# Moving one more small table into the on-chip one-hot lookup, with scratch buffers folded into the product buffer and a single reused output row

A Trainium2 kernel in raw Bass, reviewed for correctness before it was run.

## The reference

~~~python
import numpy as np
import jax
import jax.numpy as jnp
def _softmax(x, axis=-1):
    return jax.nn.softmax(x, axis=axis)
def _gelu(x):
    return jax.nn.gelu(x, approximate=True)
def _silu(x):
    return jax.nn.silu(x)
def _sigmoid(x):
    return jax.nn.sigmoid(x)
def _layernorm(x, axis=-1, eps=1e-05):
    m = jnp.mean(x, axis=axis, keepdims=True)
    v = jnp.var(x, axis=axis, keepdims=True)
    return (x - m) / jnp.sqrt(v + eps)
def _scatter_add(tgt, idx, src, axis=0):
    return tgt.at[idx].add(src)
def _segment_sum(src, seg, n):
    return jax.ops.segment_sum(src, seg, n)
kernel_name = 'mk_dlrm_tower_d1_rec_r8_5a7e67'
def setup_inputs(seed: int=0):
    np.random.seed(seed)
    _w = jnp.asarray
    def _rec_inputs():
        import jax
        import jax.numpy as jnp
        _tk = jax.random.key(seed)
        dense_ctx = jax.random.normal(jax.random.fold_in(_tk, 190), (2048, 16), jnp.float32)
        ids = jnp.stack([jax.random.randint(jax.random.fold_in(_tk, 200 + f), (2048,), 0, v, jnp.int32) for f, v in enumerate([1000, 12500, 125000, 1000, 1000, 1000, 1000, 1000, 1250, 125000, 1250, 1250, 12500, 125000, 1250, 125000, 125000, 1000, 1000, 12500, 1250, 1250, 1000, 1250, 12500, 12500, 1000, 1250, 12500, 12500, 125000, 1000])], axis=1)
        tbl_0 = 0.05 * jax.random.normal(jax.random.fold_in(_tk, 500 + 0), (1000, 16), jnp.float32)
        tbl_1 = 0.05 * jax.random.normal(jax.random.fold_in(_tk, 500 + 1), (12500, 16), jnp.float32)
        tbl_2 = 0.05 * jax.random.normal(jax.random.fold_in(_tk, 500 + 2), (125000, 16), jnp.float32)
        tbl_3 = 0.05 * jax.random.normal(jax.random.fold_in(_tk, 500 + 3), (1000, 16), jnp.float32)
        tbl_4 = 0.05 * jax.random.normal(jax.random.fold_in(_tk, 500 + 4), (1000, 16), jnp.float32)
        tbl_5 = 0.05 * jax.random.normal(jax.random.fold_in(_tk, 500 + 5), (1000, 16), jnp.float32)
        tbl_6 = 0.05 * jax.random.normal(jax.random.fold_in(_tk, 500 + 6), (1000, 16), jnp.float32)
        tbl_7 = 0.05 * jax.random.normal(jax.random.fold_in(_tk, 500 + 7), (1000, 16), jnp.float32)
        tbl_8 = 0.05 * jax.random.normal(jax.random.fold_in(_tk, 500 + 8), (1250, 16), jnp.float32)
        tbl_9 = 0.05 * jax.random.normal(jax.random.fold_in(_tk, 500 + 9), (125000, 16), jnp.float32)
        tbl_10 = 0.05 * jax.random.normal(jax.random.fold_in(_tk, 500 + 10), (1250, 16), jnp.float32)
        tbl_11 = 0.05 * jax.random.normal(jax.random.fold_in(_tk, 500 + 11), (1250, 16), jnp.float32)
        tbl_12 = 0.05 * jax.random.normal(jax.random.fold_in(_tk, 500 + 12), (12500, 16), jnp.float32)
        tbl_13 = 0.05 * jax.random.normal(jax.random.fold_in(_tk, 500 + 13), (125000, 16), jnp.float32)
        tbl_14 = 0.05 * jax.random.normal(jax.random.fold_in(_tk, 500 + 14), (1250, 16), jnp.float32)
        tbl_15 = 0.05 * jax.random.normal(jax.random.fold_in(_tk, 500 + 15), (125000, 16), jnp.float32)
        tbl_16 = 0.05 * jax.random.normal(jax.random.fold_in(_tk, 500 + 16), (125000, 16), jnp.float32)
        tbl_17 = 0.05 * jax.random.normal(jax.random.fold_in(_tk, 500 + 17), (1000, 16), jnp.float32)
        tbl_18 = 0.05 * jax.random.normal(jax.random.fold_in(_tk, 500 + 18), (1000, 16), jnp.float32)
        tbl_19 = 0.05 * jax.random.normal(jax.random.fold_in(_tk, 500 + 19), (12500, 16), jnp.float32)
        tbl_20 = 0.05 * jax.random.normal(jax.random.fold_in(_tk, 500 + 20), (1250, 16), jnp.float32)
        tbl_21 = 0.05 * jax.random.normal(jax.random.fold_in(_tk, 500 + 21), (1250, 16), jnp.float32)
        tbl_22 = 0.05 * jax.random.normal(jax.random.fold_in(_tk, 500 + 22), (1000, 16), jnp.float32)
        tbl_23 = 0.05 * jax.random.normal(jax.random.fold_in(_tk, 500 + 23), (1250, 16), jnp.float32)
        tbl_24 = 0.05 * jax.random.normal(jax.random.fold_in(_tk, 500 + 24), (12500, 16), jnp.float32)
        tbl_25 = 0.05 * jax.random.normal(jax.random.fold_in(_tk, 500 + 25), (12500, 16), jnp.float32)
        tbl_26 = 0.05 * jax.random.normal(jax.random.fold_in(_tk, 500 + 26), (1000, 16), jnp.float32)
        tbl_27 = 0.05 * jax.random.normal(jax.random.fold_in(_tk, 500 + 27), (1250, 16), jnp.float32)
        tbl_28 = 0.05 * jax.random.normal(jax.random.fold_in(_tk, 500 + 28), (12500, 16), jnp.float32)
        tbl_29 = 0.05 * jax.random.normal(jax.random.fold_in(_tk, 500 + 29), (12500, 16), jnp.float32)
        tbl_30 = 0.05 * jax.random.normal(jax.random.fold_in(_tk, 500 + 30), (125000, 16), jnp.float32)
        tbl_31 = 0.05 * jax.random.normal(jax.random.fold_in(_tk, 500 + 31), (1000, 16), jnp.float32)
        _rk = jax.random.fold_in(_tk, 7)
        W_top1 = 0.0441942 * jax.random.normal(jax.random.fold_in(_tk, 801), (512, 512), jnp.float32)
        W_top2 = 0.0441942 * jax.random.normal(jax.random.fold_in(_tk, 802), (512, 256), jnp.float32)
        W_top3 = 0.0625 * jax.random.normal(jax.random.fold_in(_tk, 803), (256, 1), jnp.float32)
        b_top1 = jnp.zeros((512,), jnp.float32)
        b_top2 = jnp.zeros((256,), jnp.float32)
        return (dense_ctx, ids, tbl_0, tbl_1, tbl_2, tbl_3, tbl_4, tbl_5, tbl_6, tbl_7, tbl_8, tbl_9, tbl_10, tbl_11, tbl_12, tbl_13, tbl_14, tbl_15, tbl_16, tbl_17, tbl_18, tbl_19, tbl_20, tbl_21, tbl_22, tbl_23, tbl_24, tbl_25, tbl_26, tbl_27, tbl_28, tbl_29, tbl_30, tbl_31, W_top1, b_top1, W_top2, b_top2, W_top3)
    dense_ctx, ids, tbl_0, tbl_1, tbl_2, tbl_3, tbl_4, tbl_5, tbl_6, tbl_7, tbl_8, tbl_9, tbl_10, tbl_11, tbl_12, tbl_13, tbl_14, tbl_15, tbl_16, tbl_17, tbl_18, tbl_19, tbl_20, tbl_21, tbl_22, tbl_23, tbl_24, tbl_25, tbl_26, tbl_27, tbl_28, tbl_29, tbl_30, tbl_31, W_top1, b_top1, W_top2, b_top2, W_top3 = _rec_inputs()
    def _L0_rec_setup():
        import jax, jax.numpy as jnp
        import numpy as np
        def _pair_indices(num_fields: int):
            row, col = ([], [])
            for i in range(num_fields - 1):
                for j in range(i + 1, num_fields):
                    row.append(i)
                    col.append(j)
            return (np.asarray(row, dtype=np.int32), np.asarray(col, dtype=np.int32))
        key = jax.random.key(seed)
        B, F, D = (2048, 32, 16)
        x = jax.random.normal(key, (B, F, D), dtype=jnp.float32)
        return {'x': x}
    _L0_rec_all = _L0_rec_setup()
    _L0_rec_in = {k: v for k, v in _L0_rec_all.items() if k in ()}
    del _L0_rec_all
    return {'dense_ctx': dense_ctx, 'ids': ids, 'tbl_0': tbl_0, 'tbl_1': tbl_1, 'tbl_2': tbl_2, 'tbl_3': tbl_3, 'tbl_4': tbl_4, 'tbl_5': tbl_5, 'tbl_6': tbl_6, 'tbl_7': tbl_7, 'tbl_8': tbl_8, 'tbl_9': tbl_9, 'tbl_10': tbl_10, 'tbl_11': tbl_11, 'tbl_12': tbl_12, 'tbl_13': tbl_13, 'tbl_14': tbl_14, 'tbl_15': tbl_15, 'tbl_16': tbl_16, 'tbl_17': tbl_17, 'tbl_18': tbl_18, 'tbl_19': tbl_19, 'tbl_20': tbl_20, 'tbl_21': tbl_21, 'tbl_22': tbl_22, 'tbl_23': tbl_23, 'tbl_24': tbl_24, 'tbl_25': tbl_25, 'tbl_26': tbl_26, 'tbl_27': tbl_27, 'tbl_28': tbl_28, 'tbl_29': tbl_29, 'tbl_30': tbl_30, 'tbl_31': tbl_31, 'W_top1': W_top1, 'b_top1': b_top1, 'W_top2': W_top2, 'b_top2': b_top2, 'W_top3': W_top3}
def reference(dense_ctx, ids, tbl_0, tbl_1, tbl_2, tbl_3, tbl_4, tbl_5, tbl_6, tbl_7, tbl_8, tbl_9, tbl_10, tbl_11, tbl_12, tbl_13, tbl_14, tbl_15, tbl_16, tbl_17, tbl_18, tbl_19, tbl_20, tbl_21, tbl_22, tbl_23, tbl_24, tbl_25, tbl_26, tbl_27, tbl_28, tbl_29, tbl_30, tbl_31, W_top1, b_top1, W_top2, b_top2, W_top3):
    import jax
    import jax.numpy as jnp
    def _L0_rec_ref(x):
        import jax, jax.numpy as jnp
        import numpy as np
        def _pair_indices(num_fields: int):
            row, col = ([], [])
            for i in range(num_fields - 1):
                for j in range(i + 1, num_fields):
                    row.append(i)
                    col.append(j)
            return (np.asarray(row, dtype=np.int32), np.asarray(col, dtype=np.int32))
        num_fields = x.shape[1]
        row, col = _pair_indices(num_fields)
        return jnp.sum(x[:, row, :] * x[:, col, :], axis=2)
    e = jnp.stack([tbl_0[ids[:, 0]], tbl_1[ids[:, 1]], tbl_2[ids[:, 2]], tbl_3[ids[:, 3]], tbl_4[ids[:, 4]], tbl_5[ids[:, 5]], tbl_6[ids[:, 6]], tbl_7[ids[:, 7]], tbl_8[ids[:, 8]], tbl_9[ids[:, 9]], tbl_10[ids[:, 10]], tbl_11[ids[:, 11]], tbl_12[ids[:, 12]], tbl_13[ids[:, 13]], tbl_14[ids[:, 14]], tbl_15[ids[:, 15]], tbl_16[ids[:, 16]], tbl_17[ids[:, 17]], tbl_18[ids[:, 18]], tbl_19[ids[:, 19]], tbl_20[ids[:, 20]], tbl_21[ids[:, 21]], tbl_22[ids[:, 22]], tbl_23[ids[:, 23]], tbl_24[ids[:, 24]], tbl_25[ids[:, 25]], tbl_26[ids[:, 26]], tbl_27[ids[:, 27]], tbl_28[ids[:, 28]], tbl_29[ids[:, 29]], tbl_30[ids[:, 30]], tbl_31[ids[:, 31]]], axis=1)
    z = _L0_rec_ref(e)
    z = z.reshape(z.shape[0], -1)
    h = jnp.concatenate([z, dense_ctx], axis=1)
    h = jnp.maximum(h @ W_top1 + b_top1, 0.0)
    h = jnp.maximum(h @ W_top2 + b_top2, 0.0)
    y = h @ W_top3
    return y
_drawn_inputs = setup_inputs
def setup_inputs(seed=0):
    import zlib
    import numpy as np
    out = dict(_drawn_inputs(seed))
    spreads = {'b_top1': (0.0, 0.1), 'b_top2': (0.0, 0.1)}
    factors = {'tbl_0': 4.938,
     'tbl_1': 4.823,
     'tbl_2': 4.627,
     'tbl_3': 4.486,
     'tbl_4': 3.969,
     'tbl_5': 5.084,
     'tbl_6': 4.379,
     'tbl_7': 4.032,
     'tbl_8': 4.652,
     'tbl_9': 4.4,
     'tbl_10': 4.424,
     'tbl_11': 4.3,
     'tbl_12': 4.211,
     'tbl_13': 4.053,
     'tbl_14': 4.747,
     'tbl_15': 4.431,
     'tbl_16': 4.121,
     'tbl_17': 4.773,
     'tbl_18': 4.191,
     'tbl_19': 4.4,
     'tbl_20': 4.221,
     'tbl_21': 4.446,
     'tbl_22': 4.568,
     'tbl_23': 4.702,
     'tbl_24': 4.664,
     'tbl_25': 4.218,
     'tbl_26': 4.504,
     'tbl_27': 4.493,
     'tbl_28': 4.703,
     'tbl_29': 4.443,
     'tbl_30': 4.5,
     'tbl_31': 4.818}
    for name, (base, spread) in spreads.items():
        noise = np.random.default_rng([zlib.crc32(name.encode()), seed]).standard_normal(out[name].shape)
        drawn = base * np.exp(spread * noise) if base else spread * noise
        out[name] = jnp.asarray(drawn.astype(out[name].dtype))
    for name, factor in factors.items():
        out[name] = (out[name] * factor).astype(out[name].dtype)
    return out
~~~

## The kernel before

This version passed the check below.

~~~python
P = 128
SPAN = 256
MOST_ROWS = 1280
MOST_SMALL = 18
def field_order(sizes):
    small = sorted((f for f, v in enumerate(sizes) if v <= MOST_ROWS), key=lambda f: (-(-sizes[f] // SPAN), f))
    small = small[:MOST_SMALL]
    return small, [f for f in range(len(sizes)) if f not in small]
def shifted_pairs(fields):
    return [(i, (i + k) % fields) for k in range(1, fields // 2 + 1)
            for i in range(fields if 2 * k < fields else fields // 2)]
def build(nc, dense, ids_flat, ids_small, ids_large, large, tbl, widths, w1, b1, w2, b2, w3, consts, out):
    import concourse.bass as bass
    from concourse import mybir
    from contextlib import ExitStack
    fp32, fp32r, bf16, i32 = mybir.dt.float32, mybir.dt.float32r, mybir.dt.bfloat16, mybir.dt.int32
    ALU, ACT = mybir.AluOpType, mybir.ActivationFunctionType
    B, L = ids_large.shape
    S = len(widths)
    F = S + L
    D = large[0].shape[1]
    DENSE = dense.shape[1]
    H1, H2 = w2.shape
    TILES = B // P
    GT = 4
    GROUPS = TILES // GT
    GB = GT * P
    HB = 2 * P
    HALVES = B // HB
    AHEAD = GT - 1
    KEEP_AHEAD = AHEAD - 1
    NPAIR = F * (F - 1) // 2
    KT1, KT2, KT3 = (NPAIR + DENSE) // P, H1 // P, H2 // P
    WRAP = F // 2
    ROW = F * D
    SHIFTS = P // F
    CAND = sum(widths)
    HIGHS = max(widths) // D
    FEW = min(widths) // D
    N_FEW = sum(w == FEW * D for w in widths)
    COLS_FEW = N_FEW * FEW * D
    OFF = [sum(widths[:f]) for f in range(S)]
    ctx = ExitStack()
    with ctx:
        def sb(name, shape, dt=fp32):
            return ctx.enter_context(nc.sbuf_tensor(name, shape, dt))
        def pb(name, shape):
            return ctx.enter_context(nc.psum_tensor(name, shape, fp32))
        def sem(name):
            return ctx.enter_context(nc.semaphore(name))
        w1_sb = sb("w1_sb", [P, 2, KT1 * H1], fp32r)
        w2_sb = sb("w2_sb", [P, 2, KT2 * H2], fp32r)
        feat = sb("feat", [P, 2, 2, KT1, GB], fp32r)
        h1 = sb("h1", [P, 2, KT2, GB], fp32r)
        h1_whole = [sb(f"h1_whole{s}", [P, GB]) for s in range(2)]
        w3_sb = sb("w3_sb", [P, KT3])
        b1_sb = sb("b1_sb", [P, KT2])
        b2_sb = sb("b2_sb", [P, KT3])
        consts_sb = sb("consts_sb", [P, consts.shape[1]])
        ident = consts_sb[:, 0:P]
        low_no = consts_sb[:, P:P + 2]
        high_no = consts_sb[:, P + 2:P + 2 + HIGHS]
        idx = [sb(f"idx{s}", [P, L], i32) for s in range(GT)]
        emb = [sb(f"emb{s}", [P, (F + WRAP) * D]) for s in range(GT)]
        prod = sb("prod", [P, KT1, P * D])
        h2 = sb("h2", [P, KT3, GB])
        y_all = sb("y_all", [1, B])
        dense_all = sb("dense_all", [P, TILES, DENSE])
        ids_f = sb("ids_f", [P, S * B // P], i32)
        low_b = sb("low_b", [P, S * B // P], bf16)
        ids_s = sb("ids_s", [P, TILES, S], i32)
        mask = sb("mask", [P, TILES * S, HIGHS])
        masked = sb("masked", [P, CAND])
        low_all = sb("low_all", [P, S * HB], bf16)
        onehot = [sb(f"onehot{s}", [P, 2, S * HB], bf16) for s in range(2)]
        parts = sb("parts", [P, 3, 2 * CAND], bf16)
        prod_flat = prod[:, :, :].rearrange("p k c -> p (k c)")
        tbl_sb = prod_flat[:, 0:2 * CAND]
        rest = prod_flat[:, 2 * CAND:4 * CAND]
        w1_whole = prod_flat[:, 4 * CAND:4 * CAND + KT1 * H1]
        w2_whole = prod_flat[:, 4 * CAND + KT1 * H1:4 * CAND + KT1 * H1 + KT2 * H2]
        low_dram = nc.dram_tensor("low_dram", (S * B,), bf16).ap()
        cand = pb("cand", [P, 3 * 512])
        pairsT = [pb(f"pairsT{s}", [P, KT1, P]) for s in range(2)]
        dense_ps = [pb(f"dense_ps{s}", [P, GB]) for s in range(2)]
        y_ps = pb("y_ps", [P, GB])
        prep_in = sem("prep_in")
        tbl_in = sem("tbl_in")
        weights_in = sem("weights_in")
        small_in = sem("small_in")
        dense_in = sem("dense_in")
        idx_in = [sem(f"idx_in{s}") for s in range(GT)]
        gathered = [sem(f"gathered{s}") for s in range(GT)]
        low_int = sem("low_int")
        low_ready = sem("low_ready")
        low_stored = sem("low_stored")
        low_in = sem("low_in")
        high_ready = sem("high_ready")
        part_ready = [sem(f"part_ready{k}") for k in range(2)]
        rest_ready = [sem(f"rest_ready{k}") for k in range(2)]
        onehot_ready = sem("onehot_ready")
        cand_ready = sem("cand_ready")
        mask_ready = sem("mask_ready")
        cand_used = sem("cand_used")
        kept = sem("kept")
        wrapped = sem("wrapped")
        multiplied = sem("multiplied")
        prod_used = sem("prod_used")
        tiles_started = sem("tiles_started")
        weight_part = sem("weight_part")
        dense_placed = sem("dense_placed")
        feat_first = sem("feat_first")
        feat_out = sem("feat_out")
        h1_first = sem("h1_first")
        h1_whole_out = sem("h1_whole_out")
        h1_out = sem("h1_out")
        dense_done = sem("dense_done")
        dense_out = sem("dense_out")
        y_done = sem("y_done")
        y_out = sem("y_out")
        stored = [sem(f"stored{s}") for s in range(2)]
        ND = KT2 + KT3
        block = ctx.enter_context(nc.Block())
        @block.sync
        def _(sp):
            idx_t = ids_large.rearrange("(t p) f -> t p f", p=P)
            sp.dma_start(idx[0][:, :], idx_t[0, :, :]).then_inc(idx_in[0], 16)
            sp.dma_start(ids_f[:, :], ids_flat).then_inc(prep_in, 16)
            for t in range(1, GT):
                sp.dma_start(idx[t][:, :], idx_t[t, :, :]).then_inc(idx_in[t], 16)
            sp.wait_ge(low_ready, 1)
            sp.dma_start(low_dram.rearrange("(p c) -> p c", p=P), low_b[:, :]).then_inc(low_stored, 16)
            sp.wait_ge(low_stored, 16)
            def load_low(h):
                row = low_dram[h * S * HB:(h + 1) * S * HB]
                sp.dma_start(low_all[:, :], row.partition_broadcast(P)).then_inc(low_in, 16)
            load_low(0)
            sp.dma_start(consts_sb[:, :], consts).then_inc(prep_in, 16)
            sp.dma_start(ids_s[:, :, :], ids_small.rearrange("(t p) f -> p t f", p=P)).then_inc(prep_in, 16)
            sp.dma_start(dense_all[:, :, :], dense.rearrange("(t p) f -> p t f", p=P)).then_inc(dense_in, 16)
            sp.dma_start(w1_whole.rearrange("p (k n) -> p k n", k=KT1),
                         w1.rearrange("(k p) n -> p k n", p=P)).then_inc(weights_in, 16)
            sp.dma_start(w2_whole.rearrange("p (k n) -> p k n", k=KT2),
                         w2.rearrange("(k p) n -> p k n", p=P)).then_inc(weights_in, 16)
            sp.dma_start(w3_sb[:, :], w3).then_inc(small_in, 16)
            sp.dma_start(b1_sb[:, :], b1).then_inc(small_in, 16)
            sp.dma_start(b2_sb[:, :], b2).then_inc(small_in, 16)
            for h in range(1, HALVES):
                sp.wait_ge(onehot_ready, 2 * h)
                load_low(h)
                for t in (2 * h, 2 * h + 1):
                    if t >= GT:
                        sp.wait_ge(gathered[t % GT], t // GT * 16 * L)
                        sp.dma_start(idx[t % GT][:, :], idx_t[t, :, :]).then_inc(idx_in[t % GT], 16)
            out_g = out.rearrange("(g b) o -> g o b", g=GROUPS)
            for g in range(GROUPS):
                sp.wait_ge(y_out, g + 1)
                sp.dma_start(out_g[g, :, :], y_all[0:1, g * GB:(g + 1) * GB]).then_inc(stored[g % 2], 16)
            for s in range(2):
                sp.wait_ge(stored[s], GROUPS // 2 * 16)
        @block.gpsimd
        def _(pool):
            def gather(g, q):
                pool.wait_ge(multiplied, g * (GT * KT1) + KT1 * (q + 1))
                pool.wait_ge(idx_in[q], g * 16 + 16)
                pool.sem_inc(tiles_started, 1)
                for f in range(L):
                    nc.gpsimd.indirect_dma_start(
                        out=emb[q][:, (S + f) * D:(S + f + 1) * D], out_offset=None, in_=large[f],
                        in_offset=bass.IndirectOffsetOnAxis(ap=idx[q][:, f:f + 1], axis=0),
                    ).then_inc(gathered[q], 16)
            gather(0, 0)
            pool.wait_ge(weight_part, 2)
            for w, whole in ((w1_sb, w1_whole), (w2_sb, w2_whole)):
                nc.gpsimd.tensor_tensor(w[:, 1, :], whole, w[:, 0, :].bitcast(fp32), ALU.subtract).then_inc(weight_part, 1)
            for q in range(1, GT):
                gather(0, q)
            with pool.Fori(1, GROUPS) as g:
                for q in range(GT):
                    gather(g, q)
        def window(t, first, step, count, size):
            a = t[:, :]
            return bass.AP(a.tensor, a.offset + first, [list(a.ap[0]), [step, count], [1, size]])
        @block.vector
        def _(dve):
            dve.sem_inc(multiplied, GT * KT1)
            dve.wait_ge(prep_in, 16)
            nc.vector.tensor_single_scalar(ids_f[:, :], ids_f[:, :], SPAN - 1, ALU.bitwise_and).then_inc(low_int, 1)
            dve.wait_ge(low_int, 1)
            nc.vector.tensor_copy(low_b[:, :], ids_f[:, :]).then_inc(low_ready, 1)
            def make_onehot(half, s):
                dve.wait_ge(low_in, half * 16 + 16)
                for k in range(2):
                    nc.vector.tensor_single_scalar(onehot[s][:, k, :], low_all[:, :], low_no[:, k:k + 1],
                                                   ALU.is_equal).then_inc(onehot_ready, 1)
            def keep(t, q):
                e = emb[q]
                kinds = [(0, N_FEW, 0, FEW), (N_FEW, S - N_FEW, COLS_FEW, HIGHS)]
                tile_mask = mask[:, :, :].rearrange("p (t f) h -> p t f h", f=S)[:, t, :, :]
                dve.wait_ge(cand_used, t + 2)
                for f0, n, c0, m in kinds:
                    last = nc.vector.tensor_tensor(
                        masked[:, c0:c0 + n * m * D].rearrange("p (f h d) -> p f h d", h=m, d=D),
                        masked[:, c0:c0 + n * m * D].rearrange("p (f h d) -> p f h d", h=m, d=D),
                        tile_mask[:, f0:f0 + n, 0:m].unsqueeze(3).to_broadcast([P, n, m, D]), ALU.mult)
                last.then_inc(mask_ready, 1)
                dve.wait_ge(mask_ready, t + 2)
                for f0, n, c0, m in kinds:
                    last = nc.vector.tensor_reduce(
                        e[:, f0 * D:(f0 + n) * D].rearrange("p (f d) -> p f d", d=D),
                        masked[:, c0:c0 + n * m * D].rearrange("p (f h d) -> p f d h", h=m, d=D),
                        mybir.AxisListType.X, ALU.add)
                last.then_inc(kept, 1)
            def multiply(t, q, k):
                e = emb[q]
                dve.wait_ge(prod_used, t * KT1 + (k + 1))
                first = (k * SHIFTS + 1) * D
                whole = SHIFTS if k < KT1 - 1 else SHIFTS - 1
                last = nc.vector.tensor_tensor(
                    prod[:, k, 0:whole * ROW].rearrange("p (k r) -> p k r", r=ROW),
                    window(e, 0, 0, whole, ROW), window(e, first, D, whole, ROW), ALU.mult)
                if whole < SHIFTS:
                    last = nc.vector.tensor_tensor(prod[:, k, whole * ROW:whole * ROW + ROW // 2],
                                                   e[:, 0:ROW // 2], e[:, ROW // 2:ROW], ALU.mult)
                last.then_inc(multiplied, 1)
            def second_feat(t, g, q):
                dve.wait_ge(feat_first, t + 1)
                at = slice(q * P, (q + 1) * P)
                nc.vector.tensor_tensor(feat[:, 1, :, :, at][:, g % 2, :, :], pairsT[q % 2][:, :, :],
                                        feat[:, 0, :, :, at][:, g % 2, :, :].bitcast(fp32), ALU.subtract).then_inc(feat_out, 1)
            def second_h1(G, n):
                dve.wait_ge(h1_first, G * KT2 + (n + 1))
                nc.vector.tensor_tensor(h1[:, 1, n, :], h1_whole[n % 2][:, :], h1[:, 0, n, :].bitcast(fp32),
                                        ALU.subtract).then_inc(h1_out, 1)
            for k in range(2):
                half = slice(k * CAND, (k + 1) * CAND)
                dve.wait_ge(part_ready[k], 1)
                nc.vector.tensor_tensor(rest[:, half], tbl_sb[:, half], parts[:, 0, half], ALU.subtract).then_inc(rest_ready[k], 1)
            for k in range(2):
                half = slice(k * CAND, (k + 1) * CAND)
                dve.wait_ge(rest_ready[k], 1)
                dve.wait_ge(part_ready[k], 2)
                nc.vector.tensor_tensor(parts[:, 2, half], rest[:, half], parts[:, 1, half], ALU.subtract).then_inc(part_ready[k], 1)
            dve.wait_ge(prep_in, 3 * 16)
            make_onehot(0, 0)
            nc.vector.tensor_single_scalar(ids_s[:, :, :], ids_s[:, :, :], SPAN.bit_length() - 1,
                                           ALU.logical_shift_right).then_inc(high_ready, 1)
            dve.wait_ge(high_ready, 1)
            nc.vector.tensor_tensor(
                mask[:, :, :], ids_s[:, :, :].rearrange("p t f -> p (t f)").unsqueeze(2).to_broadcast([P, TILES * S, HIGHS]),
                high_no.unsqueeze(1).to_broadcast([P, TILES * S, HIGHS]), ALU.is_equal).then_inc(mask_ready, 1)
            make_onehot(1, 1)
            dve.wait_ge(mask_ready, 1)
            keep(0, 0)
            def group(g, first, last):
                for q in range(GT):
                    t = g * GT + q
                    dve.wait_ge(wrapped, t + 1)
                    dve.wait_ge(gathered[q], g * (16 * L) + 16 * L)
                    multiply(t, q, 0)
                    multiply(t, q, 1)
                    if q % 2 == 0 and not last:
                        dve.wait_ge(cand_ready, t + 2)
                        make_onehot(g * 2 + (q // 2 + 2), q // 2)
                    if first and q == 0:
                        dve.wait_ge(weight_part, 4)
                    if not first and q == 2:
                        second_h1(g - 1, 0)
                        second_h1(g - 1, 1)
                    multiply(t, q, 2)
                    multiply(t, q, 3)
                    if first and q == 0:
                        nc.vector.memset(prod[:, KT1 - 1, (P - DENSE) * D:P * D], 0.0).then_inc(dense_placed, 1)
                        keep(1, 1)
                    if q:
                        second_feat(t - 1, g, q - 1)
                    elif not first:
                        second_feat(t - 1, g - 1, GT - 1)
                    if not first and q == 2:
                        second_h1(g - 1, 2)
                        second_h1(g - 1, 3)
                    if not (last and q >= 2):
                        keep(t + KEEP_AHEAD, (q + KEEP_AHEAD) % GT)
            group(0, True, False)
            with dve.Fori(1, GROUPS - 1) as g:
                group(g, False, False)
            group(GROUPS - 1, False, True)
            second_feat(TILES - 1, GROUPS - 1, GT - 1)
            for n in range(KT2):
                second_h1(GROUPS - 1, n)
        @block.tensor
        def _(pe):
            pe.sem_inc(prod_used, KT1)
            def look_up(t, q):
                pe.wait_ge(onehot_ready, t + 2 - q % 2)
                pe.wait_ge(cand_used, t + 1)
                s, c = q // 2, (q % 2) * P
                for f in range(S):
                    for k in range(2):
                        for part in range(3):
                            last = nc.tensor.matmul(
                                cand[:, OFF[f]:OFF[f] + widths[f]],
                                onehot[s][:, k, f * HB + c:f * HB + c + P],
                                parts[:, part, k * CAND + OFF[f]:k * CAND + OFF[f] + widths[f]],
                                start=(k == 0 and part == 0), stop=(k == 1 and part == 2))
                last.then_inc(cand_ready, 1)
            def transpose_and_sum(t, q):
                pe.wait_ge(feat_out, t + 1)
                for k in range(KT1):
                    if k == KT1 - 1:
                        pe.wait_ge(dense_placed, t + 2)
                    pe.wait_ge(multiplied, t * KT1 + (GT * KT1 + k + 1))
                    src = prod[:, k, :].rearrange("p (q d) -> p d q", d=D)
                    for d in range(D):
                        last = nc.tensor.matmul(pairsT[q % 2][:, k, :], src[:, d, :], ident, is_transpose=True,
                                                start=(d == 0), stop=(d == D - 1))
                    last.then_inc(prod_used, 1)
            def product(ps, w, x, n, m, kt):
                for k in range(kt):
                    for i, j in ((0, 0), (0, 1), (1, 0)):
                        last = nc.tensor.matmul(ps[:, :], w[:, i, k * n + m * P:k * n + (m + 1) * P], x(j, k),
                                                start=(k + i + j == 0), stop=(k == kt - 1 and i == 1))
                last.then_inc(dense_done, 1)
            def layer_12(G, n):
                pe.wait_ge(dense_out, G * ND + (n + 1))
                if n < KT2:
                    if n == 0:
                        pe.wait_ge(feat_out, G * GT + (GT + 2))
                    product(dense_ps[n % 2], w1_sb, lambda j, k: feat[:, j, :, k, :][:, G % 2, :], H1, n, KT1)
                else:
                    if n == KT2:
                        pe.wait_ge(h1_out, G * KT2 + (KT2 + 2))
                    product(dense_ps[n % 2], w2_sb, lambda j, k: h1[:, j, k, :], H2, n - KT2, KT2)
            def layer_3(G):
                pe.wait_ge(dense_out, G * ND + (ND + 2))
                for k in range(KT3):
                    last = nc.tensor.matmul(y_ps[0:1, :], w3_sb[:, k:k + 1], h2[:, k, :],
                                            start=(k == 0), stop=(k == KT3 - 1))
                last.then_inc(y_done, 1)
            def dense_piece(G, q):
                if q < GT - 1:
                    layer_12(G, 2 * q)
                    layer_12(G, 2 * q + 1)
                else:
                    layer_3(G)
            for k in range(2):
                pe.wait_ge(part_ready[k], 3)
            for t in range(AHEAD):
                look_up(t, t)
            pe.wait_ge(small_in, 3 * 16)
            pe.wait_ge(prep_in, 3 * 16)
            def group(g, first, last):
                for q in range(GT):
                    t = g * GT + q
                    if first and q == 0:
                        transpose_and_sum(t, q)
                        look_up(AHEAD, AHEAD)
                        pe.wait_ge(weight_part, 4)
                        continue
                    if not (last and q):
                        look_up(t + AHEAD, (q + AHEAD) % GT)
                    transpose_and_sum(t, q)
                    if not first:
                        dense_piece(g - 1, q)
            group(0, True, False)
            with pe.Fori(1, GROUPS - 1) as g:
                group(g, False, False)
            group(GROUPS - 1, False, True)
            for q in range(GT):
                dense_piece(GROUPS - 1, q)
        @block.scalar
        def _(act):
            act.sem_inc(feat_out, 2)
            act.sem_inc(cand_used, 1)
            act.sem_inc(dense_out, 2)
            act.sem_inc(h1_out, 2)
            act.dma_start(tbl_sb, tbl).then_inc(tbl_in, 16)
            act.wait_ge(tbl_in, 16)
            for k in range(2):
                half = slice(k * CAND, (k + 1) * CAND)
                nc.scalar.copy(parts[:, 0, half], tbl_sb[:, half]).then_inc(part_ready[k], 1)
            for k in range(2):
                half = slice(k * CAND, (k + 1) * CAND)
                act.wait_ge(rest_ready[k], 1)
                nc.scalar.copy(parts[:, 1, half], rest[:, half]).then_inc(part_ready[k], 1)
            act.wait_ge(weights_in, 2 * 16)
            for w, whole in ((w1_sb, w1_whole), (w2_sb, w2_whole)):
                nc.scalar.copy(w[:, 0, :], whole).then_inc(weight_part, 1)
            def store_cand(t):
                if not (isinstance(t, int) and t == 0):
                    act.wait_ge(kept, t)
                act.wait_ge(cand_ready, t + 1)
                nc.scalar.copy(masked[:, :], cand[:, 0:CAND]).then_inc(cand_used, 1)
            def wrap(t, q):
                act.wait_ge(kept, t + 1)
                nc.scalar.copy(emb[q][:, ROW:ROW + WRAP * D], emb[q][:, 0:WRAP * D]).then_inc(wrapped, 1)
            def place_dense(t):
                act.wait_ge(prod_used, t * KT1 + KT1)
                nc.scalar.copy(prod[:, KT1 - 1, (P - DENSE) * D:P * D].rearrange("p (f d) -> p f d", d=D)[:, :, 0],
                               dense_all[:, t, :]).then_inc(dense_placed, 1)
            def first_feat(t, g, q):
                act.wait_ge(prod_used, t * KT1 + 2 * KT1)
                nc.scalar.copy(feat[:, 0, :, :, q * P:(q + 1) * P][:, g % 2, :, :], pairsT[q % 2][:, :, :]
                               ).then_inc(feat_first, 1)
            def dense_piece(G, q):
                if q < GT - 1:
                    for n in (2 * q, 2 * q + 1):
                        act.wait_ge(dense_done, G * ND + (n + 1))
                        if n < KT2:
                            act.wait_ge(h1_out, G * KT2 + (n + 1))
                            nc.scalar.activation(h1_whole[n % 2][:, :], dense_ps[n % 2][:, :], ACT.Relu,
                                                 bias=b1_sb[:, n:n + 1]).then_inc(dense_out, 1)
                            act.wait_ge(dense_out, G * ND + (n + 3))
                            nc.scalar.copy(h1[:, 0, n, :], h1_whole[n % 2][:, :]).then_inc(h1_first, 1)
                        else:
                            m = n - KT2
                            nc.scalar.activation(h2[:, m, :], dense_ps[n % 2][:, :], ACT.Relu,
                                                 bias=b2_sb[:, m:m + 1]).then_inc(dense_out, 1)
                else:
                    act.wait_ge(y_done, G + 1)
                    nc.scalar.copy(y_all[0:1, bass.ts(G, GB)], y_ps[0:1, :]).then_inc(y_out, 1)
            store_cand(0)
            wrap(0, 0)
            store_cand(1)
            act.wait_ge(dense_in, 16)
            def group(g, first, last):
                for q in range(GT):
                    t = g * GT + q
                    if first and q == 0:
                        act.wait_ge(dense_placed, 1)
                    place_dense(t)
                    if first and q == 0:
                        wrap(1, 1)
                        store_cand(2)
                    if not (last and q >= 2):
                        wrap(t + KEEP_AHEAD, (q + KEEP_AHEAD) % GT)
                    if not (last and q):
                        store_cand(t + AHEAD)
                    first_feat(t, g, q)
                    if not first:
                        dense_piece(g - 1, q)
            act.wait_ge(small_in, 3 * 16)
            group(0, True, False)
            with act.Fori(1, GROUPS - 1) as g:
                group(g, False, False)
            group(GROUPS - 1, False, True)
            for q in range(GT):
                dense_piece(GROUPS - 1, q)
def kernel(**inputs):
    import numpy as np
    import concourse.bacc as bacc
    from concourse import mybir
    from concourse.bass_utils import run_bass_kernel_spmd as run
    ids = np.asarray(inputs["ids"])
    B, F = ids.shape
    tables = [np.asarray(inputs[f"tbl_{f}"]) for f in range(F)]
    D = tables[0].shape[1]
    small, large = field_order([t.shape[0] for t in tables])
    order = small + large
    row_of = {}
    for i in range(F - 1):
        for j in range(i + 1, F):
            row_of[i, j] = len(row_of)
    w1 = np.asarray(inputs["W_top1"])
    rows = [row_of[min(order[i], order[j]), max(order[i], order[j])] for i, j in shifted_pairs(F)]
    rows += range(len(rows), w1.shape[0])
    highs = [-(-tables[f].shape[0] // SPAN) for f in small]
    blocks = []
    for f, n in zip(small, highs):
        padded = np.zeros((n * SPAN, D), np.float32)
        padded[:tables[f].shape[0]] = tables[f]
        blocks.append(padded.reshape(n, 2, P, D).transpose(2, 1, 0, 3).reshape(P, 2, n * D))
    tbl = np.concatenate(blocks, axis=2)
    HB = 2 * P
    ids_flat = np.ascontiguousarray(ids[:, small].reshape(B // HB, HB, len(small)).transpose(0, 2, 1)).reshape(P, -1)
    consts = np.zeros((P, P + 2 + max(highs)), np.float32)
    consts[:, :P] = np.eye(P, dtype=np.float32)
    consts[:, P] = np.arange(P)
    consts[:, P + 1] = np.arange(P, 2 * P)
    consts[:, P + 2:] = np.arange(max(highs))
    b1, b2, w3 = (np.asarray(inputs[k]) for k in ("b_top1", "b_top2", "W_top3"))
    host = {
        "dense": np.asarray(inputs["dense_ctx"]),
        "ids_flat": ids_flat,
        "ids_small": np.ascontiguousarray(ids[:, small]),
        "ids_large": np.ascontiguousarray(ids[:, large]),
        "tbl": tbl.reshape(P, -1),
        "w1": np.ascontiguousarray(w1[rows]),
        "b1": np.ascontiguousarray(b1.reshape(-1, P).T),
        "w2": np.asarray(inputs["W_top2"]),
        "b2": np.ascontiguousarray(b2.reshape(-1, P).T),
        "w3": np.ascontiguousarray(w3.reshape(-1, P).T),
        "consts": consts,
    }
    names = list(host)
    for f in large:
        host[f"tbl_{f}"] = tables[f]
    nc = bacc.Bacc("TRN2", target_bir_lowering=False, num_devices=1)
    ap = {k: nc.dram_tensor(f"in_{k}", v.shape, mybir.dt.from_np(v.dtype), kind="ExternalInput").ap()
          for k, v in host.items()}
    out = nc.dram_tensor("out_y", (B, 1), mybir.dt.float32, kind="ExternalOutput").ap()
    build(nc, ap["dense"], ap["ids_flat"], ap["ids_small"], ap["ids_large"], [ap[f"tbl_{f}"] for f in large],
          ap["tbl"], [n * D for n in highs], ap["w1"], ap["b1"], ap["w2"], ap["b2"], ap["w3"], ap["consts"], out)
    r = run(nc, [{f"in_{k}": v for k, v in host.items()}], core_ids=[0])
    return r.results[0]["out_y"]
~~~

## The change

The kernel looks up small embedding tables with one-hot matmuls and gathers the large ones by indirect DMA. This version raises the number of on-chip tables from 18 to 19, which removes one gather per tile. To make room, the table remainder is computed in place, the flat ids borrow part of the product buffer, and one 512-wide output row replaces the full-length one. The first index load moves to the ScalarE queue, so the first gather can start without taking a place in the Sync queue.

~~~diff
--- before.py
+++ after.py
@@ -1,8 +1,8 @@
 P = 128
 SPAN = 256
 MOST_ROWS = 1280
-MOST_SMALL = 18
+MOST_SMALL = 19
 def field_order(sizes):
     small = sorted((f for f, v in enumerate(sizes) if v <= MOST_ROWS), key=lambda f: (-(-sizes[f] // SPAN), f))
     small = small[:MOST_SMALL]
     return small, [f for f in range(len(sizes)) if f not in small]
@@ -63,11 +63,10 @@
         idx = [sb(f"idx{s}", [P, L], i32) for s in range(GT)]
         emb = [sb(f"emb{s}", [P, (F + WRAP) * D]) for s in range(GT)]
         prod = sb("prod", [P, KT1, P * D])
         h2 = sb("h2", [P, KT3, GB])
-        y_all = sb("y_all", [1, B])
+        y = sb("y", [1, GB])
         dense_all = sb("dense_all", [P, TILES, DENSE])
-        ids_f = sb("ids_f", [P, S * B // P], i32)
         low_b = sb("low_b", [P, S * B // P], bf16)
         ids_s = sb("ids_s", [P, TILES, S], i32)
         mask = sb("mask", [P, TILES * S, HIGHS])
         masked = sb("masked", [P, CAND])
@@ -75,11 +74,14 @@
         onehot = [sb(f"onehot{s}", [P, 2, S * HB], bf16) for s in range(2)]
         parts = sb("parts", [P, 3, 2 * CAND], bf16)
         prod_flat = prod[:, :, :].rearrange("p k c -> p (k c)")
         tbl_sb = prod_flat[:, 0:2 * CAND]
-        rest = prod_flat[:, 2 * CAND:4 * CAND]
-        w1_whole = prod_flat[:, 4 * CAND:4 * CAND + KT1 * H1]
-        w2_whole = prod_flat[:, 4 * CAND + KT1 * H1:4 * CAND + KT1 * H1 + KT2 * H2]
+        W1_AT = 2 * P * D
+        W2_AT = W1_AT + KT1 * H1
+        IDS_AT = W2_AT + KT2 * H2
+        w1_whole = prod_flat[:, W1_AT:W2_AT]
+        w2_whole = prod_flat[:, W2_AT:IDS_AT]
+        ids_f = prod_flat[:, IDS_AT:IDS_AT + S * B // P].bitcast(i32)
         low_dram = nc.dram_tensor("low_dram", (S * B,), bf16).ap()
         cand = pb("cand", [P, 3 * 512])
         pairsT = [pb(f"pairsT{s}", [P, KT1, P]) for s in range(2)]
         dense_ps = [pb(f"dense_ps{s}", [P, GB]) for s in range(2)]
@@ -117,16 +119,15 @@
         dense_done = sem("dense_done")
         dense_out = sem("dense_out")
         y_done = sem("y_done")
         y_out = sem("y_out")
-        stored = [sem(f"stored{s}") for s in range(2)]
+        stored = sem("stored")
         ND = KT2 + KT3
         block = ctx.enter_context(nc.Block())
         @block.sync
         def _(sp):
             idx_t = ids_large.rearrange("(t p) f -> t p f", p=P)
-            sp.dma_start(idx[0][:, :], idx_t[0, :, :]).then_inc(idx_in[0], 16)
-            sp.dma_start(ids_f[:, :], ids_flat).then_inc(prep_in, 16)
+            sp.dma_start(ids_f, ids_flat).then_inc(prep_in, 16)
             for t in range(1, GT):
                 sp.dma_start(idx[t][:, :], idx_t[t, :, :]).then_inc(idx_in[t], 16)
             sp.wait_ge(low_ready, 1)
             sp.dma_start(low_dram.rearrange("(p c) -> p c", p=P), low_b[:, :]).then_inc(low_stored, 16)
@@ -154,11 +155,10 @@
                         sp.dma_start(idx[t % GT][:, :], idx_t[t, :, :]).then_inc(idx_in[t % GT], 16)
             out_g = out.rearrange("(g b) o -> g o b", g=GROUPS)
             for g in range(GROUPS):
                 sp.wait_ge(y_out, g + 1)
-                sp.dma_start(out_g[g, :, :], y_all[0:1, g * GB:(g + 1) * GB]).then_inc(stored[g % 2], 16)
-            for s in range(2):
-                sp.wait_ge(stored[s], GROUPS // 2 * 16)
+                sp.dma_start(out_g[g, :, :], y[:, :]).then_inc(stored, 16)
+            sp.wait_ge(stored, GROUPS * 16 + 16)
         @block.gpsimd
         def _(pool):
             def gather(g, q):
                 pool.wait_ge(multiplied, g * (GT * KT1) + KT1 * (q + 1))
@@ -184,11 +184,11 @@
         @block.vector
         def _(dve):
             dve.sem_inc(multiplied, GT * KT1)
             dve.wait_ge(prep_in, 16)
-            nc.vector.tensor_single_scalar(ids_f[:, :], ids_f[:, :], SPAN - 1, ALU.bitwise_and).then_inc(low_int, 1)
+            nc.vector.tensor_single_scalar(ids_f, ids_f, SPAN - 1, ALU.bitwise_and).then_inc(low_int, 1)
             dve.wait_ge(low_int, 1)
-            nc.vector.tensor_copy(low_b[:, :], ids_f[:, :]).then_inc(low_ready, 1)
+            nc.vector.tensor_copy(low_b[:, :], ids_f).then_inc(low_ready, 1)
             def make_onehot(half, s):
                 dve.wait_ge(low_in, half * 16 + 16)
                 for k in range(2):
                     nc.vector.tensor_single_scalar(onehot[s][:, k, :], low_all[:, :], low_no[:, k:k + 1],
@@ -234,14 +234,14 @@
                                         ALU.subtract).then_inc(h1_out, 1)
             for k in range(2):
                 half = slice(k * CAND, (k + 1) * CAND)
                 dve.wait_ge(part_ready[k], 1)
-                nc.vector.tensor_tensor(rest[:, half], tbl_sb[:, half], parts[:, 0, half], ALU.subtract).then_inc(rest_ready[k], 1)
+                nc.vector.tensor_tensor(tbl_sb[:, half], tbl_sb[:, half], parts[:, 0, half], ALU.subtract).then_inc(rest_ready[k], 1)
             for k in range(2):
                 half = slice(k * CAND, (k + 1) * CAND)
                 dve.wait_ge(rest_ready[k], 1)
                 dve.wait_ge(part_ready[k], 2)
-                nc.vector.tensor_tensor(parts[:, 2, half], rest[:, half], parts[:, 1, half], ALU.subtract).then_inc(part_ready[k], 1)
+                nc.vector.tensor_tensor(parts[:, 2, half], tbl_sb[:, half], parts[:, 1, half], ALU.subtract).then_inc(part_ready[k], 1)
             dve.wait_ge(prep_in, 3 * 16)
             make_onehot(0, 0)
             nc.vector.tensor_single_scalar(ids_s[:, :, :], ids_s[:, :, :], SPAN.bit_length() - 1,
                                            ALU.logical_shift_right).then_inc(high_ready, 1)
@@ -373,17 +373,19 @@
             act.sem_inc(feat_out, 2)
             act.sem_inc(cand_used, 1)
             act.sem_inc(dense_out, 2)
             act.sem_inc(h1_out, 2)
+            act.sem_inc(stored, 16)
+            act.dma_start(idx[0][:, :], ids_large[0:P, :]).then_inc(idx_in[0], 16)
             act.dma_start(tbl_sb, tbl).then_inc(tbl_in, 16)
             act.wait_ge(tbl_in, 16)
             for k in range(2):
                 half = slice(k * CAND, (k + 1) * CAND)
                 nc.scalar.copy(parts[:, 0, half], tbl_sb[:, half]).then_inc(part_ready[k], 1)
             for k in range(2):
                 half = slice(k * CAND, (k + 1) * CAND)
                 act.wait_ge(rest_ready[k], 1)
-                nc.scalar.copy(parts[:, 1, half], rest[:, half]).then_inc(part_ready[k], 1)
+                nc.scalar.copy(parts[:, 1, half], tbl_sb[:, half]).then_inc(part_ready[k], 1)
             act.wait_ge(weights_in, 2 * 16)
             for w, whole in ((w1_sb, w1_whole), (w2_sb, w2_whole)):
                 nc.scalar.copy(w[:, 0, :], whole).then_inc(weight_part, 1)
             def store_cand(t):
@@ -417,9 +419,10 @@
                             nc.scalar.activation(h2[:, m, :], dense_ps[n % 2][:, :], ACT.Relu,
                                                  bias=b2_sb[:, m:m + 1]).then_inc(dense_out, 1)
                 else:
                     act.wait_ge(y_done, G + 1)
-                    nc.scalar.copy(y_all[0:1, bass.ts(G, GB)], y_ps[0:1, :]).then_inc(y_out, 1)
+                    act.wait_ge(stored, G * 16 + 16)
+                    nc.scalar.copy(y[:, :], y_ps[0:1, :]).then_inc(y_out, 1)
             store_cand(0)
             wrap(0, 0)
             store_cand(1)
             act.wait_ge(dense_in, 16)
~~~

## The check

The check is the build for the chip, then a run in the instruction-level simulator with its race detector on. The run must end, and the outputs must be finite and agree with the reference within bounds. The ways it can end:

A. it passes
B. a data race: two accesses to the same memory (SBUF, PSUM or DRAM) that nothing orders, a PSUM bank conflict among them
C. a semaphore race: a wait that different increments can meet, or an increment or clear that is not ordered with a wait and can change what the wait sees
D. deadlock or hang: instructions wait on each other for ever, whether the build finds the cycle, the simulator stops, or the run times out
E. NaN or inf turns up in an output or on the way
F. wrong values: finite, but they differ from the reference by more than the check allows
G. a read of memory that was never written or still holds another tile's data, or an access out of bounds
H. the build refuses the kernel: no space, an operand or instruction that the hardware rules do not allow, or a check of the builder such as low-precision accumulation
I. the chip stops the program with an error

## The review, before the run

**Sizes.** There are 11 tables of 1000 rows (4 blocks) and 8 of 1250 (5 blocks). So S = 19, L = 13 and CAND = 84·16 = 1344.

**PSUM.** `cand` holds 1536 columns in three banks.
- The 64-wide outputs start at 0, 64, …, 640, and 512 falls on an edge.
- The 80-wide ones start at 704, 784, 864, 944, 1024, 1104, 1184 and 1264, so 1024 is also an edge. No matmul output crosses a bank.
- The total stays at eight banks (3+2+2+1).

**SBUF.** By hand count the old kernel takes about 211.9 KB per partition and the new one about 208.9 KB. `y` saves 6 KB and `ids_f` is gone, while `onehot`, `low_all` and `parts` grow less than that. It fits where the old one fitted.

**Overlay in `prod_flat` (8192 columns).**
- `tbl_sb` is 0–2688, `w1_whole` 4096–6144, `w2_whole` 6144–7168 and `ids_f` 7168–7472. All are disjoint.
- `multiply(0,0,0)` and `multiply(0,0,1)` write only below 4096. `multiply` 2 and 3 come after `dve.wait_ge(weight_part, 4)`, which covers both ScalarE copies and both Pool subtractions.
- `ids_f` is last read by the VectorE copy into `low_b`. That copy is finished before `low_in` can rise, through `low_ready` and `low_stored`, and `make_onehot` waits on `low_in`.
- Product block 3 is fully written before TensorE reads it: 0–1792 by `multiply`, the rest by the memset and `place_dense`.

**In-place remainder.**
- VectorE overwrites half k of `tbl_sb` only after `part_ready[k]` reaches 1, so the first ScalarE copy of that half is done.
- ScalarE reads the remainder after `rest_ready[k]`. VectorE waits for `part_ready[k]` at 2 before its last subtraction.
- `multiply(0,0,0)` reuses the bytes later. It waits on `wrapped`, which follows `kept`, the lookup and `part_ready[k]` at 3.
- The arithmetic is unchanged, and input and output are the same elements.

**`idx[0]`.** ScalarE's queue fills it and Pool waits for 16. The Sync reload for tile 4 waits for `gathered[0]` at 208. The two increments of `idx_in[0]` from different queues are therefore ordered through Pool.

**`y` and `stored`.**
- ScalarE seeds 16, and copy G waits for `G * 16 + 16`. Copy 1 needs 32, which is the seed plus store 0. Store g is issued only after `y_out` reaches g+1.
- Only one store is in flight at a time, so one semaphore cannot mix completions. The last wait is 80 = 16 + 4·16.
- The Trainium skill (DMA: Bandwidth & Descriptors) advises a dedicated DMA semaphore that is zero at first DMA use. Seeding departs from that. The seed is still a multiple of 16 and is ordered before every store through `y_out`.

**New cycle risk: the least trusted place.** Sync issues stores only after its whole half loop, and ScalarE now waits for a store inside group 2.
- ScalarE reaches `dense_piece(1, 3)` after `store_cand(14)`. That needs `look_up(14)`, then `onehot_ready` at 16, so `load_low(7)` has already landed.
- ScalarE has also passed `first_feat(11)`. That needs tile 11 multiplied, so tiles 10 and 11 are gathered and `gathered[2]` and `gathered[3]` stand at 624.
- These are exactly Sync's last two gather waits, `t // GT * 16 * L` = 3·208. `y_out` is already 1 from group 1.
- Sync can therefore leave the loop and store without anything further from ScalarE. Later groups need only the previous store.

**Layouts.**
- `ids_flat` is [128, 304], matching `S * B // P`, and the bitcast keeps four-byte elements.
- Each `low_dram` half is 4864 elements, matching `low_all`.
- `keep` splits as 11·64 = 704 and 8·80 = 640, filling `masked` exactly.
- No use of `rest`, `y_all` or the old `stored` list remains.

**Numerics.** Field 27 now goes through three bf16 parts like its neighbours, so the error stays at fp32 level.

Chances: A 87%, B 3%, C 3%, D 2%, E 0.5%, F 1%, G 1%, H 2%, I 0.5%.

Forecast: A

## The result

The version passed the check.

## An earlier try

An earlier version of this change failed with a data race:

~~~text
RaceCondition: Single-core race (core 0)
WRITE(prod) without proper synchronization with prior op READ(prod) which is Pool instruction #19, but this WRITE is only synchronized with Pool instructions through #4.
Prior Instruction I-160 :  PL TensorTensor wait:S[weight_part]>=2 out=[dt.float32r@w1_sb_set+2048:[[4096, 128], [1, 2048]]] in=[dt.float32@prod_set+2688:[[8192, 128], [1, 2048]], dt.float32@w1_sb_set:[[4096, 128], [1, 2048]]] op=AluOpType.subtract  update:S[weight_part]++1
Current Instruction I-512 : DVE TensorTensor wait:S[prod_used]>=2 out=[dt.float32@prod_set+2048:[[8192, 128], [1, 2048]]] in=[dt.float32@emb0_set:[[768, 128], [0, 4], [1, 512]], dt.float32@emb0_set+80:[[768, 128], [16, 4], [1, 512]]] op=AluOpType.mult  update:S[multiplied]++1
~~~

From that version to this one:

~~~diff
--- before.py
+++ after.py
@@ -75,9 +75,12 @@
         parts = sb("parts", [P, 3, 2 * CAND], bf16)
         prod_flat = prod[:, :, :].rearrange("p k c -> p (k c)")
         tbl_sb = prod_flat[:, 0:2 * CAND]
-        w1_whole = prod_flat[:, 2 * CAND:2 * CAND + KT1 * H1]
-        w2_whole = prod_flat[:, 2 * CAND + KT1 * H1:2 * CAND + KT1 * H1 + KT2 * H2]
-        ids_f = prod_flat[:, 2 * CAND + KT1 * H1 + KT2 * H2:2 * CAND + KT1 * H1 + KT2 * H2 + S * B // P].bitcast(i32)
+        W1_AT = 2 * P * D
+        W2_AT = W1_AT + KT1 * H1
+        IDS_AT = W2_AT + KT2 * H2
+        w1_whole = prod_flat[:, W1_AT:W2_AT]
+        w2_whole = prod_flat[:, W2_AT:IDS_AT]
+        ids_f = prod_flat[:, IDS_AT:IDS_AT + S * B // P].bitcast(i32)
         low_dram = nc.dram_tensor("low_dram", (S * B,), bf16).ap()
         cand = pb("cand", [P, 3 * 512])
         pairsT = [pb(f"pairsT{s}", [P, KT1, P]) for s in range(2)]
~~~

## Why

The earlier try shows which place was dangerous. The other places are closed by counting through the code; no run shown leaves one of their lines out.

**Weights inside `prod`.** In the failing version `w1_whole` began at `2 * CAND` = 2·1344 = 2688 and ended at 4736. Product block 1 covers columns 2048 to 4096, so the two overlapped. The report names a VectorE write at `prod_set+2048` waiting for `prod_used` >= 2. For t = 0 that is k = 1, since the wait is `t * KT1 + (k + 1)`.

The prior operation is Pool's subtraction reading `prod_set+2688`. VectorE's only wait for Pool's two subtractions, `dve.wait_ge(weight_part, 4)`, stands after `multiply(t, q, 1)`, so nothing ordered that read before the write.

The passing version moves the weights up to `W1_AT = 2 * P * D` = 4096, the first column of block 2. Blocks 0 and 1 may now be written before the wait, and blocks 2 and 3 come after it. The kernel before began its weights at 4·1264 = 5056, also past 4096. Packing the region tightly was what broke the placement.

**Why the overlays exist.** With CAND = 1344 the old layout would end at 4·1344 + 2048 + 1024 = 8448, past the 8192 columns of `prod`. Dropping `rest` and subtracting in place solves this. `ids_f` then fits at 7168 to 7472. Its last reader is the VectorE copy into `low_b`, which ends before `low_ready`, the store, `load_low` and therefore `make_onehot`.

**In-place remainder.** VectorE overwrites a half of `tbl_sb` only after `dve.wait_ge(part_ready[k], 1)`, when ScalarE's first copy has finished. ScalarE then reads the remainder after `act.wait_ge(rest_ready[k], 1)`. Without the first wait, ScalarE's copy could race with the overwrite (not run). Product writes over these bytes come after `wrapped`, hence after a lookup that waited for `part_ready[k]` at 3.

**One output row.** Copy G waits for `act.wait_ge(stored, G * 16 + 16)`, and store g is issued after `y_out` reaches g + 1.
- The seed of 16 lets copy 0 run.
- Copy 1 needs 32, so store 0 has finished reading `y`.
- The final wait is 4·16 + 16 = 80.

Without the seed, copy 0 would wait for store 0, which itself waits for copy 0 (not run).

**Sync against ScalarE.** Sync stores only after its loop over halves. ScalarE first depends on a store in `dense_piece(1, 3)`, late in group 2.
- `store_cand(14)` precedes it. It requires `onehot_ready` at 16, so `load_low(7)` has landed.
- `first_feat(11)` also precedes it, so tiles 10 and 11 are gathered and `gathered[2]` and `gathered[3]` have reached 3·208 = 624.

Those are Sync's last gather waits, so Sync can leave its loop without more from ScalarE.

**Lookup.** The 19 widths sum to 1344 of the 1536 columns of `cand`, with edges at 512 and 1024, so no output crosses a bank.

The evidence gives no error size, and it tests no single removal other than the weight placement.

## On a chip

The page "DMA: Bandwidth & Descriptors" says a DMA semaphore must be 0 at its first DMA use, while `act.sem_inc(stored, 16)` makes it 16 before the first store; what a chip does with that is not shown. No chip run is shown, so real timing and speed are open as well.

## The review in hindsight

The forecast was right. The deciding step was comparing columns with program order: "`multiply(0,0,0)` and `multiply(0,0,1)` write only below 4096", followed by noting that blocks 2 and 3 come after `dve.wait_ge(weight_part, 4)`. That is the exact condition the earlier try violated with weights at 2688.

The cycle check was also done with real counts: 16 for `onehot_ready`, 624 for the gather semaphores, and 32 for the second copy of `y`.

The ranking is open to question, although both places held in the run and the chances put a data race (3%) above a deadlock (2%). The Sync store cycle was called the least trusted place, and the overlay was listed among the ordinary items. Yet the overlay has no slack at the lower edge of the weights: `W1_AT` equals the first column written after the wait, and any smaller start would overlap an unguarded product write. The review gave the right numbers but did not say that the margin was zero.

## What to carry to other kernels

When scratch data is folded into a buffer that is later filled block by block, list the column range of each block and mark which blocks are written before the wait that frees the scratch. Every reader on every engine counts, including a slow one on another engine, as Pool's late read of the weights did here. Packing the scratch closer together can move it into a block that no wait protects, so check its start against the block boundary as well as against the end of its neighbour.
